# A change to a kernel

A Trainium2 kernel in raw Bass. Each change is traced through the code before it is run; then its result is given, and at the end why.

## The inputs

The reference program's inputs, by name, type and shape:

~~~text
r_x_dense: float32 [512, 13]
r_x_sparse: int32 [512, 26]
L0_rec_emb_tables: float32 [26, 12500, 32]
L0_rec_lin_tables: float32 [26, 12500]
L0_rec_W0: float32 [845, 1024]
L0_rec_b0: float32 [1024]
L0_rec_W1: float32 [1024, 512]
L0_rec_b1: float32 [512]
L0_rec_W2: float32 [512, 256]
L0_rec_b2: float32 [256]
L0_rec_Wout: float32 [256, 1]
L0_rec_bout: float32 [1]
~~~

## The kernel

This version passes the check below.

~~~python
from contextlib import ExitStack
import concourse.bass as bass
from concourse import mybir
ALU = mybir.AluOpType
ACT = mybir.ActivationFunctionType
AX = mybir.AxisListType
F32 = mybir.dt.float32
I32 = mybir.dt.int32
U8 = mybir.dt.uint8
P = 128
BLOCK = 32
BANK = 512
QUADS = 6
SLICES = QUADS + 1
TAIL_SLICE = QUADS
BLOCKS = 16
RING = 4
WHOLE = range(6)
QUARTERS = P // BLOCK
BY_ROW = ((4, 7), (4, 11), (4, 15))
LOADED = 32
BATCHES = len(BY_ROW) * P // LOADED
SP_ROWS = [(unit * P + a, n) for unit in range(3) for a, n in ((0, 32), (32, 32), (64, 32))]
ACT_ROWS = {2 * n + 1: [(n // 2 * P + 96 + n % 2 * 16, 16)] for n in range(6)}
def slice_order(b):
    early = [q for q in range(QUADS) if (q, b) in BY_ROW]
    return [TAIL_SLICE] + early + [q for q in range(QUADS) if q not in early]
def slices_before(b):
    return 1 + sum((q, b) in BY_ROW for q in range(QUADS))
def gather_order():
    order = [(TAIL_SLICE, 0)]
    for b in range(BLOCKS):
        if b % 2 == 1 and b != BLOCKS - 1:
            order.append((TAIL_SLICE, b // 2 + 1))
        order += [(q, b) for q in range(QUADS) if (q, b) not in BY_ROW]
    return order
def deepfm(nc, table, cyclic, first_slots, slots, single_slots, w0, w1, w2, dense_t, columns, spreads, out):
    rows, ROW = table.shape
    D = ROW - 1
    BATCH = out.shape[0]
    EXTRA = dense_t.shape[0]
    IN, H1 = w0.shape
    H2, H3 = w2.shape
    PAIR = P // 2
    TAIL = PAIR + EXTRA
    FEATURES = (IN - EXTRA) // D
    VOCAB = rows // FEATURES
    PAIRS = BLOCKS // 2
    FIRST = first_slots.shape[2]
    GATHERS = FIRST + slots.shape[2]
    ROW_BYTES = 4 * ROW
    M1, M2, M3 = H1 // P, H2 // P, H3 // P
    assert BATCH == BLOCKS * BLOCK and D == BLOCK and QUADS * P + TAIL == IN and H3 == 2 * P
    BOUT, SEL = 0, 1
    COLUMNS = columns.shape[1]
    with ExitStack() as ctx:
        def sb(name, shape, dt=F32):
            return ctx.enter_context(nc.sbuf_tensor(name, shape, dt))
        def ps(name, shape):
            return ctx.enter_context(nc.psum_tensor(name, shape, F32))
        def sem(name):
            return ctx.enter_context(nc.semaphore(name))
        slot = [sb("first_slot", [P, 2, FIRST], I32), sb("slot", [P, 2, GATHERS - FIRST], I32)]
        low = sb("low", [P, GATHERS])
        row_id = sb("row_id", [P, GATHERS], I32)
        single_slot = sb("single_slot", [BATCHES, 3, LOADED], I32)
        single_wrap = sb("single_wrap", [BATCHES, LOADED])
        single_wrapped = sb("single_wrapped", [BATCHES, LOADED])
        single_low = sb("single_low", [BATCHES, LOADED])
        first_byte = sb("first_byte", [BATCHES, LOADED], I32)
        quad_rows = sb("quad_rows", [P, QUADS, BLOCKS, ROW])
        pair_rows = sb("pair_rows", [P, PAIRS, ROW])
        x_t = sb("x_t", [P, SLICES, BATCH])
        w0_sb = sb("w0_sb", [P, SLICES, H1])
        w1_sb = sb("w1_sb", [P, M1, H2])
        w2_sb = sb("w2_sb", [P, M2, H3])
        col = sb("col", [P, COLUMNS])
        weight = sb("weight", [P, 1])
        warm = sb("warm", [1, 1])
        quad_squares = sb("quad_squares", [P, BLOCKS, QUADS, D])
        pair_squares = sb("pair_squares", [P, PAIRS, D])
        quad_sq = sb("quad_sq", [P, BLOCKS])
        pair_sq = sb("pair_sq", [P, PAIRS])
        quad_lin = sb("quad_lin", [P, BLOCKS])
        part = sb("part", [P, BLOCKS])
        pair_part = sb("pair_part", [P, PAIRS])
        emb_sum = sb("emb_sum", [P, BATCH])
        spread = sb("spread", [P, (H3 + H2 + H3) // QUARTERS])
        zero_row = sb("zero_row", [1, P])
        r1 = sb("r1", [P, BLOCKS, H1 // QUARTERS])
        r2 = sb("r2", [P, BLOCKS, H2 // QUARTERS])
        h1_t = sb("h1_t", [P, BLOCKS, M1, BLOCK])
        h2_t = sb("h2_t", [P, BLOCKS, M2, BLOCK])
        r3 = sb("r3", [P, BLOCKS, H3 // QUARTERS])
        dnn = sb("dnn", [P, BLOCKS])
        s_sq = sb("s_sq", [P, BATCH])
        probs = sb("probs", [1, BATCH])
        ps1 = ps("ps1", [P, M1 // 2, 2, BANK // 2])
        ps2 = ps("ps2", [P, M2 // 2, 2, BANK // 2])
        ps3 = ps("ps3", [P, M3, BANK // 2])
        ps_row = ps("ps_row", [P, BANK])
        slot_loaded = [sem(f"slot_loaded{n}") for n in range(2)]
        single_slot_loaded = sem("single_slot_loaded")
        single_step = sem("single_step")
        first_bytes_ready = sem("first_bytes_ready")
        row_landed = [sem(f"row_landed{n}") for n in range(len(BY_ROW))]
        col_loaded = sem("col_loaded")
        dense_loaded = sem("dense_loaded")
        w0_loaded = [sem(f"w0_loaded{k}") for k in range(SLICES)]
        w1_loaded = [sem(f"w1_loaded{k}") for k in range(2)]
        w2_loaded = sem("w2_loaded")
        warm_set = sem("warm_set")
        id_step = sem("id_step")
        ids_ready = sem("ids_ready")
        stored = sem("stored")
        weight_set = sem("weight_set")
        zeroed = sem("zeroed")
        zero_row_set = sem("zero_row_set")
        spread_loaded = sem("spread_loaded")
        opened = sem("opened")
        l1_biased = sem("l1_biased")
        l2_biased = sem("l2_biased")
        pair_gathered = [sem(f"pair_gathered{n}") for n in range(BLOCKS // 2)]
        gathered = [[sem(f"gathered{b}_{q}") for q in range(QUADS)] for b in range(RING)]
        x_ready = [sem(f"x_ready{b}") for b in range(BLOCKS)]
        l0_done = sem("l0_done")
        r1_ready = sem("r1_ready")
        h1_t_ready = sem("h1_t_ready")
        l1_done = sem("l1_done")
        r2_ready = sem("r2_ready")
        h2_t_ready = sem("h2_t_ready")
        l2_done = sem("l2_done")
        dnn_ready = sem("dnn_ready")
        emb_step = sem("emb_step")
        emb_ready = sem("emb_ready")
        squares_ready = sem("squares_ready")
        lin_ready = sem("lin_ready")
        pair_part_ready = sem("pair_part_ready")
        part_ready = sem("part_ready")
        part_full = sem("part_full")
        s_done = sem("s_done")
        s_sq_ready = sem("s_sq_ready")
        logit_done = sem("logit_done")
        probs_ready = sem("probs_ready")
        l0_whole = [ps1[:, 2 * n, :, :].rearrange("p a b -> p (a b)")[:, 0:H1 // QUARTERS] for n in range(2)]
        l0_split = [[ps1[:, 2 * n + half, 0, 0:P] for half in range(2)] for n in range(2)]
        def l0_halves(n):
            if n in WHOLE:
                return [l0_whole[n % 2][:, half * P:(half + 1) * P] for half in range(2)]
            return l0_split[n % 2]
        l1_out = ps2[:, 0, 0, 0:H2 // QUARTERS]
        l2_out = ps2[:, 1, 0, 0:H3 // QUARTERS]
        out_weight = spread[:, 0:H3 // QUARTERS]
        l1_bias = spread[:, H3 // QUARTERS:(H3 + H2) // QUARTERS]
        l2_bias = spread[:, (H3 + H2) // QUARTERS:]
        s_out = ps3[0:BLOCK, 0, 0:D]
        row_out = ps_row[0:1, 0:BLOCK]
        cols = [slice(b * BLOCK, (b + 1) * BLOCK) for b in range(BLOCKS)]
        block = ctx.enter_context(nc.Block())
        table_bytes = table.rearrange("a b -> (a b)").bitcast(U8)
        def fetch_rows(queue, engine, first, count):
            batch, at = divmod(first, LOADED)
            queue.wait_ge(first_bytes_ready, 1)
            _, bytes_ = nc.values_load_multi_w_load_instructions(
                first_byte[batch:batch + 1, at:at + count], engines=[engine], min_val=0,
                max_val=(rows - 1) * ROW_BYTES,
                skip_runtime_bounds_check_because="VectorE has clamped these rows into the table")
            for single, byte in enumerate(bytes_, first):
                unit, p = divmod(single, P)
                q, b = BY_ROW[unit]
                queue.dma_start(quad_rows[p:p + 1, q, b, :].bitcast(U8),
                                table_bytes[bass.ds(byte, ROW_BYTES)].rearrange("(a b) -> a b", a=1)
                                ).then_inc(row_landed[unit], 16)
        @block.sync
        def _(sp):
            sp.dma_start(slot[0][:], first_slots).then_inc(slot_loaded[0], 16)
            sp.dma_start(single_slot[:], single_slots).then_inc(single_slot_loaded, 16)
            sp.dma_start(slot[1][:], slots).then_inc(slot_loaded[1], 16)
            for first, count in SP_ROWS:
                fetch_rows(sp, mybir.EngineType.SP, first, count)
            whole = out.rearrange("(a b) -> a b", a=1)
            last = (BLOCKS - 1) * BLOCK
            sp.wait_ge(probs_ready, BLOCKS - 1)
            sp.dma_start(whole[:, 0:last], probs[:, 0:last]).then_inc(stored, 16)
            sp.wait_ge(probs_ready, BLOCKS)
            sp.dma_start(whole[:, last:], probs[:, last:]).then_inc(stored, 16)
            sp.wait_ge(stored, 32)
        @block.gpsimd
        def _(pool):
            def gather(done, dst, at):
                pool.indirect_dma_start(
                    out=dst, out_offset=None, in_=cyclic,
                    in_offset=bass.IndirectOffsetOnAxis(ap=row_id[:, at:at + 1], axis=0),
                ).then_inc(done, 16)
            pool.wait_ge(ids_ready, 1)
            for at, (k, b) in enumerate(gather_order()):
                if at == FIRST:
                    pool.wait_ge(ids_ready, 2)
                if k == TAIL_SLICE:
                    gather(pair_gathered[b], pair_rows[:, b, :], at)
                else:
                    if k == 0 and b >= RING:
                        pool.wait_ge(x_ready[b - RING], SLICES)
                    gather(gathered[b % RING][k], quad_rows[:, k, b, :], at)
        @block.vector
        def _(dve):
            nc.vector.memset(warm[:], 0.0).then_inc(warm_set, 1)
            nc.vector.memset(weight[:], 0.5).then_inc(weight_set, 1)
            nc.vector.memset(zero_row[:], 0.0).then_inc(zero_row_set, 1)
            def row_ids(piece, some):
                raw, second = slot[piece][:, 0, :], slot[piece][:, 1, :]
                dve.wait_ge(slot_loaded[piece], 16)
                nc.vector.scalar_tensor_tensor(low[:, some], raw, float(VOCAB - 1), second, ALU.min, ALU.add
                                               ).then_inc(id_step, 1)
                dve.wait_ge(id_step, piece + 1)
                nc.vector.scalar_tensor_tensor(row_id[:, some], second, -float(VOCAB), low[:, some], ALU.add, ALU.max
                                               ).then_inc(ids_ready, 1)
            row_ids(0, slice(0, FIRST))
            raw, row0, byte0 = (single_slot[:, n, :] for n in range(3))
            dve.wait_ge(single_slot_loaded, 16)
            nc.vector.tensor_scalar(single_wrap[:], raw, 0.0, float(VOCAB), ALU.is_lt, ALU.mult).then_inc(single_step, 1)
            nc.vector.scalar_tensor_tensor(single_low[:], raw, float(VOCAB - 1), row0, ALU.min, ALU.add
                                           ).then_inc(single_step, 1)
            dve.wait_ge(single_step, 2)
            nc.vector.tensor_tensor(single_wrapped[:], single_wrap[:], single_low[:], ALU.add).then_inc(single_step, 1)
            dve.wait_ge(single_step, 3)
            nc.vector.scalar_tensor_tensor(first_byte[:], single_wrapped[:], float(ROW_BYTES), byte0, ALU.mult, ALU.max
                                           ).then_inc(first_bytes_ready, 1)
            row_ids(1, slice(FIRST, GATHERS))
            nc.vector.memset(s_sq[:], 0.0).then_inc(zeroed, 1)
            def turn_quads(n, places):
                for i in places:
                    q = slice_order(n)[i]
                    if (q, n) in BY_ROW:
                        dve.wait_ge(row_landed[BY_ROW.index((q, n))], P * 16)
                    else:
                        before = sum((q, b) not in BY_ROW for b in range(n % RING, n, RING))
                        dve.wait_ge(gathered[n % RING][q], before * 16 + 16)
                    nc.vector.transpose(x_t[:, q, cols[n]], quad_rows[:, q, n, 0:D]
                                        ).then_inc(x_ready[n], 1)
            def sum_block(n):
                dve.wait_ge(x_ready[n], SLICES)
                nc.vector.tensor_reduce(emb_sum[:, cols[n]],
                                        x_t[:, 0:QUADS, cols[n]].rearrange("p q b -> p b q"),
                                        AX.X, ALU.add).then_inc(emb_step, 1)
                nc.vector.tensor_reduce(quad_lin[:, n:n + 1], quad_rows[:, :, n:n + 1, D].rearrange("p q n -> p n q"),
                                        AX.X, ALU.add).then_inc(lin_ready, 1)
                dve.wait_ge(emb_step, n + 1)
                nc.vector.tensor_tensor(emb_sum[0:PAIR, cols[n]], emb_sum[0:PAIR, cols[n]],
                                        x_t[0:PAIR, TAIL_SLICE, cols[n]], ALU.add).then_inc(emb_ready, 1)
            def finish_part(n):
                half, pair = n % 2, n // 2
                rows_ = slice(half * PAIR, (half + 1) * PAIR)
                dve.wait_ge(lin_ready, n + 1)
                dve.wait_ge(squares_ready, n + 1)
                nc.vector.scalar_tensor_tensor(part[:, n:n + 1], quad_sq[:, n:n + 1], -0.5, quad_lin[:, n:n + 1],
                                               ALU.mult, ALU.add).then_inc(part_ready, 1)
                if half == 0:
                    nc.vector.scalar_tensor_tensor(pair_part[:, pair:pair + 1], pair_sq[:, pair:pair + 1], -0.5,
                                                   pair_rows[:, pair, D:D + 1], ALU.mult, ALU.add
                                                   ).then_inc(pair_part_ready, 1)
                dve.wait_ge(part_ready, n + 1)
                dve.wait_ge(pair_part_ready, n // 2 + 1)
                nc.vector.tensor_tensor(part[rows_, n:n + 1], part[rows_, n:n + 1], pair_part[rows_, pair:pair + 1],
                                        ALU.add).then_inc(part_full, 1)
            def turn_pair(n):
                dve.wait_ge(pair_gathered[n // 2], 16)
                for h in range(2):
                    nc.vector.transpose(x_t[0:PAIR, TAIL_SLICE, cols[n + h]],
                                        pair_rows[h * PAIR:(h + 1) * PAIR, n // 2, 0:D]
                                        ).then_inc(x_ready[n + h], 1)
            turn_pair(0)
            turn_quads(0, range(1, SLICES))
            dve.wait_ge(spread_loaded, 16)
            dve.wait_ge(opened, 2)
            nc.vector.tensor_copy(l1_out, l1_bias).then_inc(l1_biased, 1)
            nc.vector.tensor_copy(l2_out, l2_bias).then_inc(l2_biased, 1)
            for n in range(BLOCKS):
                more = n + 1 < BLOCKS
                last = not more
                early = slices_before(n + 1)
                if early > 1:
                    turn_quads(n + 1, range(1, early))
                for part_ in range(4 if last else 2):
                    wide = H1 // QUARTERS // (4 if last else 2)
                    piece = slice(part_ * wide, (part_ + 1) * wide)
                    half = part_ // 2 if last else part_
                    dve.wait_ge(l0_done, 2 * n + half + 1)
                    nc.vector.tensor_scalar(r1[:, n, piece], l0_halves(n)[half][:, part_ * wide % P:part_ * wide % P + wide],
                                            0.0, None, ALU.max).then_inc(r1_ready, 1)
                    dve.wait_ge(r1_ready, 2 * n + part_ + 1)
                    nc.vector.transpose(h1_t[:, n, part_ * wide // BLOCK:(part_ + 1) * wide // BLOCK, :],
                                        r1[:, n, piece].rearrange("p (c i) -> p c i", i=BLOCK)
                                        ).then_inc(h1_t_ready, 1)
                if n > 0:
                    dve.wait_ge(dnn_ready, n)
                    nc.vector.tensor_copy(l2_out, l2_bias).then_inc(l2_biased, 1)
                    finish_part(n - 1)
                if more:
                    if n % 2 == 0 and n + 2 < BLOCKS:
                        turn_pair(n + 2)
                    turn_quads(n + 1, [early])
                sum_block(n)
                if more:
                    turn_quads(n + 1, [early + 1])
                dve.wait_ge(l1_done, n + 1)
                for part_ in range(2 if last else 1):
                    wide = H2 // QUARTERS // (2 if last else 1)
                    piece = slice(part_ * wide, (part_ + 1) * wide)
                    nc.vector.tensor_scalar(r2[:, n, piece], l1_out[:, piece], 0.0, None, ALU.max).then_inc(r2_ready, 1)
                    dve.wait_ge(r2_ready, n + part_ + 1)
                    nc.vector.transpose(h2_t[:, n, part_ * wide // BLOCK:(part_ + 1) * wide // BLOCK, :],
                                        r2[:, n, piece].rearrange("p (c i) -> p c i", i=BLOCK)
                                        ).then_inc(h2_t_ready, 1)
                if more:
                    nc.vector.tensor_copy(l1_out, l1_bias).then_inc(l1_biased, 1)
                    turn_quads(n + 1, [early + 2])
                else:
                    finish_part(n)
                dve.wait_ge(l2_done, n + 1)
                nc.vector.scalar_tensor_tensor(r3[:, n, :], l2_out, 0.0, out_weight, ALU.max, ALU.mult,
                                               accum_out=dnn[:, n:n + 1]).then_inc(dnn_ready, 1)
                if more:
                    turn_quads(n + 1, range(early + 3, SLICES))
        @block.tensor
        def _(pe):
            def quarter(weights, j):
                return weights.rearrange("p (c j i) -> p j c i", j=QUARTERS, i=BLOCK)[:, j]
            def in_quarter(ps_, j):
                return ps_[j * BLOCK:(j + 1) * BLOCK, :].rearrange("p (c i) -> p c i", i=BLOCK)
            def l0_slices(n, places):
                for i in places:
                    k = slice_order(n)[i]
                    rows_ = TAIL if k == TAIL_SLICE else P
                    if n == 0:
                        pe.wait_ge(w0_loaded[k], 16)
                    pe.wait_ge(x_ready[n], i + 1)
                    if n in WHOLE:
                        for j in range(QUARTERS):
                            mm = nc.tensor.matmul(in_quarter(l0_whole[n % 2], j), x_t[0:rows_, k, cols[n]],
                                                  quarter(w0_sb[0:rows_, k, :], j),
                                                  start=(i == 0), stop=(i == SLICES - 1), skip_group_check=True)
                        if i == SLICES - 1:
                            mm.then_inc(l0_done, 2)
                        continue
                    for half in range(2):
                        some = slice(half * M1 // 2, (half + 1) * M1 // 2)
                        for j in range(QUARTERS):
                            mm = nc.tensor.matmul(in_quarter(l0_halves(n)[half], j), x_t[0:rows_, k, cols[n]],
                                                  quarter(w0_sb[0:rows_, k, :], j)[:, some],
                                                  start=(i == 0), stop=(i == SLICES - 1), skip_group_check=True)
                        if i == SLICES - 1:
                            mm.then_inc(l0_done, 1)
            def open_sums():
                pe.wait_ge(zero_row_set, 1)
                for out_ in (l1_out, l2_out):
                    width = out_.shape[1]
                    for j in range(QUARTERS):
                        mm = nc.tensor.matmul(out_[j * BLOCK:(j + 1) * BLOCK, :], zero_row[:, 0:BLOCK],
                                              zero_row[:, 0:width], start=True, stop=False, skip_group_check=True)
                    mm.then_inc(opened, 1)
            def l1_all(n):
                pe.wait_ge(l1_biased, n + 1)
                for c in range(M1):
                    if n == 0 and c % (M1 // 2) == 0:
                        pe.wait_ge(w1_loaded[c // (M1 // 2)], 16)
                    turned = M1 // (4 if n == BLOCKS - 1 else 2)
                    if c % turned == 0:
                        pe.wait_ge(h1_t_ready, 2 * n + c // turned + 1)
                    for j in range(QUARTERS):
                        mm = nc.tensor.matmul(in_quarter(l1_out, j), h1_t[:, n, c, :],
                                              quarter(w1_sb[:, c, :], j), start=False, stop=(c == M1 - 1),
                                              skip_group_check=True)
                mm.then_inc(l1_done, 1)
            def l2_all(n):
                pe.wait_ge(l2_biased, n + 1)
                if n == 0:
                    pe.wait_ge(w2_loaded, 16)
                turned = M2 // (2 if n == BLOCKS - 1 else 1)
                for c in range(M2):
                    if c % turned == 0:
                        pe.wait_ge(h2_t_ready, n + c // turned + 1)
                    for j in range(QUARTERS):
                        mm = nc.tensor.matmul(in_quarter(l2_out, j), h2_t[:, n, c, :],
                                              quarter(w2_sb[:, c, :], j), start=False, stop=(c == M2 - 1),
                                              skip_group_check=True)
                mm.then_inc(l2_done, 1)
            def sum_features(n):
                pe.wait_ge(emb_ready, n + 1)
                nc.tensor.matmul(s_out, col[:, SEL:SEL + BLOCK], emb_sum[:, cols[n]], start=True, stop=True
                                 ).then_inc(s_done, 1)
            def logits(n):
                if n > 0:
                    pe.wait_ge(probs_ready, n)
                pe.wait_ge(part_full, n + 1)
                nc.tensor.matmul(row_out, part[:, n:n + 1], col[:, SEL:SEL + BLOCK],
                                 start=True, stop=False, skip_group_check=True)
                pe.wait_ge(s_sq_ready, n + 1)
                nc.tensor.matmul(row_out, weight[:], s_sq[:, cols[n]], start=False, stop=False,
                                 skip_group_check=True)
                pe.wait_ge(dnn_ready, n + 1)
                nc.tensor.matmul(row_out, dnn[:, n:n + 1], col[:, SEL:SEL + BLOCK],
                                 start=False, stop=True, skip_group_check=True).then_inc(logit_done, 1)
            open_sums()
            pe.wait_ge(dense_loaded, 16)
            pe.wait_ge(col_loaded, 16)
            pe.wait_ge(weight_set, 1)
            l0_slices(0, range(SLICES))
            for n in range(BLOCKS):
                more = n + 1 < BLOCKS
                early = slices_before(n + 1)
                if more:
                    l0_slices(n + 1, range(early))
                l1_all(n)
                if more:
                    l0_slices(n + 1, range(early, early + 2))
                if n > 0:
                    logits(n - 1)
                sum_features(n)
                l2_all(n)
                if more:
                    l0_slices(n + 1, range(early + 2, SLICES))
            logits(BLOCKS - 1)
        @block.scalar
        def _(act):
            act.wait_ge(slot_loaded[0], 16)
            act.dma_start(x_t[PAIR:TAIL, TAIL_SLICE, :], dense_t).then_inc(dense_loaded, 16)
            act.dma_start(w0_sb[0:TAIL, TAIL_SLICE, :], w0[QUADS * P:IN, :]).then_inc(w0_loaded[TAIL_SLICE], 16)
            act.dma_start(col[:], columns).then_inc(col_loaded, 16)
            for k in range(QUADS):
                act.dma_start(w0_sb[:, k, :], w0[k * P:k * P + P, :]).then_inc(w0_loaded[k], 16)
            act.dma_start(spread[:], spreads).then_inc(spread_loaded, 16)
            w1_rows = w1.rearrange("(m p) n -> p m n", p=P)
            half = M1 // 2
            for n in range(2):
                act.dma_start(w1_sb[:, n * half:(n + 1) * half, :], w1_rows[:, n * half:(n + 1) * half, :]
                              ).then_inc(w1_loaded[n], 16)
            act.dma_start(w2_sb[:], w2.rearrange("(m p) n -> p m n", p=P)).then_inc(w2_loaded, 16)
            def sigmoid(n):
                act.wait_ge(logit_done, n + 1)
                nc.scalar.activation(probs[:, cols[n]], row_out, ACT.Sigmoid,
                                     bias=col[0:1, BOUT:BOUT + 1]).then_inc(probs_ready, 1)
            act.wait_ge(warm_set, 1)
            nc.scalar.activation(warm[:], warm[:], ACT.Sigmoid)
            act.wait_ge(col_loaded, 16)
            for n in range(BLOCKS):
                act.wait_ge(x_ready[n], SLICES)
                if n % 2 == 0:
                    nc.scalar.activation(pair_squares[:, n // 2, :], pair_rows[:, n // 2, 0:D], ACT.Square,
                                         accum_out=pair_sq[:, n // 2:n // 2 + 1])
                nc.scalar.activation(quad_squares[:, n], quad_rows[:, :, n, 0:D], ACT.Square,
                                     accum_out=quad_sq[:, n:n + 1]).then_inc(squares_ready, 1)
                if n == 0:
                    for first, count in ACT_ROWS.get(n, []):
                        fetch_rows(act, mybir.EngineType.Activation, first, count)
                    act.wait_ge(zeroed, 1)
                else:
                    sigmoid(n - 1)
                act.wait_ge(s_done, n + 1)
                nc.scalar.activation(s_sq[0:BLOCK, cols[n]], s_out, ACT.Square).then_inc(s_sq_ready, 1)
                for first, count in ACT_ROWS.get(n, []) if n > 0 else []:
                    fetch_rows(act, mybir.EngineType.Activation, first, count)
            sigmoid(BLOCKS - 1)
def kernel(r_x_dense, r_x_sparse, L0_rec_emb_tables, L0_rec_lin_tables, L0_rec_W0, L0_rec_b0,
           L0_rec_W1, L0_rec_b1, L0_rec_W2, L0_rec_b2, L0_rec_Wout, L0_rec_bout):
    import numpy as np
    import concourse.bacc as bacc
    from concourse.bass_utils import run_bass_kernel_spmd
    emb, lin = np.asarray(L0_rec_emb_tables), np.asarray(L0_rec_lin_tables)
    features, vocab, d = emb.shape
    batch = r_x_sparse.shape[0]
    per_quad = P // BLOCK
    blocks = batch // BLOCK
    table = np.concatenate([emb, lin[:, :, None]], axis=2).reshape(features * vocab, d + 1)
    def by_gather(x):
        x = x.reshape(blocks, BLOCK, features).transpose(0, 2, 1)
        columns = []
        for k, b in gather_order():
            if k == TAIL_SLICE:
                columns.append(x[2 * b:2 * b + 2, QUADS * per_quad:, :].reshape(P))
            else:
                columns.append(x[b, k * per_quad:(k + 1) * per_quad, :].reshape(P))
        return np.stack(columns, axis=1)
    first_row = np.broadcast_to(np.arange(0, features * vocab, vocab, dtype=np.int32), (batch, features))
    second_copy = 2 * first_row + np.int32(vocab)
    slots = np.stack([by_gather(np.asarray(r_x_sparse)), by_gather(second_copy)], axis=1)
    first = 2 * QUADS + 2
    cyclic = np.concatenate([table.reshape(features, vocab, d + 1)] * 2, axis=1).reshape(2 * features * vocab, d + 1)
    def by_row(x):
        x = x.reshape(blocks, BLOCK, features).transpose(0, 2, 1)
        return np.concatenate([x[b, q * per_quad:(q + 1) * per_quad, :].reshape(P) for q, b in BY_ROW])
    row_bytes = 4 * (d + 1)
    single_slots = np.stack([by_row(np.asarray(r_x_sparse)).reshape(BATCHES, LOADED),
                             by_row(first_row).reshape(BATCHES, LOADED),
                             by_row(first_row * np.int32(row_bytes)).reshape(BATCHES, LOADED)], axis=1)
    def spread(x):
        return np.repeat(np.asarray(x).reshape(-1, per_quad, BLOCK).transpose(1, 0, 2).reshape(per_quad, -1), BLOCK, axis=0)
    bout = np.broadcast_to(np.asarray(L0_rec_bout).reshape(1, 1), (P, 1))
    sel = np.tile(np.eye(BLOCK, dtype=np.float32), (per_quad, per_quad))
    columns = np.concatenate([bout, sel], axis=1)
    dense = np.asarray(r_x_dense)
    arrays = {
        "table": table, "cyclic": cyclic, "first_slots": slots[:, :, :first], "slots": slots[:, :, first:], "single_slots": single_slots,
        "w0": np.concatenate([np.asarray(L0_rec_W0), np.asarray(L0_rec_b0)[None, :]], axis=0),
        "w1": np.asarray(L0_rec_W1), "w2": np.asarray(L0_rec_W2),
        "dense_t": np.concatenate([dense.T, np.ones((1, batch), dense.dtype)], axis=0), "columns": columns,
        "spreads": np.concatenate([spread(L0_rec_Wout), spread(L0_rec_b1), spread(L0_rec_b2)], axis=1),
    }
    arrays = {k: np.ascontiguousarray(a) for k, a in arrays.items()}
    nc = bacc.Bacc("TRN2", target_bir_lowering=False, num_devices=1)
    args = [nc.dram_tensor(k, a.shape, mybir.dt.from_np(a.dtype), kind="ExternalInput").ap()
            for k, a in arrays.items()]
    out = nc.dram_tensor("out", (batch,), F32, kind="ExternalOutput").ap()
    deepfm(nc, *args, out)
    r = run_bass_kernel_spmd(nc, [arrays], core_ids=[0])
    return r.results[0]["out"]
~~~

## The check

Each version is built for the chip and then run in the instruction-level simulator with its race detector on. The run must end, and the outputs must be finite and agree with the reference within bounds. A version can fail by a data race, a semaphore race, a deadlock, NaN or inf, wrong values, a read of memory that it has not written, or a refusal by the build. The simulator fills memory that was never written with NaN and refuses most reads of bytes that still belong to an earlier tile.

## Change 1, to the kernel above

~~~diff
--- before.py
+++ after.py
@@ -15,6 +15,7 @@
 TAIL_SLICE = QUADS
 BLOCKS = 16
 RING = 4
+FILLED = range(4, 15)
 WHOLE = range(6)
 QUARTERS = P // BLOCK
 BY_ROW = ((4, 7), (4, 11), (4, 15))
@@ -328,12 +329,17 @@
                 return weights.rearrange("p (c j i) -> p j c i", j=QUARTERS, i=BLOCK)[:, j]
             def in_quarter(ps_, j):
                 return ps_[j * BLOCK:(j + 1) * BLOCK, :].rearrange("p (c i) -> p c i", i=BLOCK)
+            def fill(n, k):
+                nc.tensor.matmul(ps1[0:BLOCK, 2 * (n % 2), 1, 0:P], x_t[:, k, cols[n]], w0_sb[:, k, 0:P],
+                                 start=True, stop=True, skip_group_check=True)
             def l0_slices(n, places):
                 for i in places:
                     k = slice_order(n)[i]
                     rows_ = TAIL if k == TAIL_SLICE else P
                     if n == 0:
                         pe.wait_ge(w0_loaded[k], 16)
+                    if n in FILLED and i >= SLICES - 3:
+                        fill(n, slice_order(n)[i - 1])
                     pe.wait_ge(x_ready[n], i + 1)
                     if n in WHOLE:
                         for j in range(QUARTERS):
@@ -420,6 +426,9 @@
                 l2_all(n)
                 if more:
                     l0_slices(n + 1, range(early + 2, SLICES))
+                if n + 2 == BLOCKS:
+                    fill(n + 1, 0)
+                    fill(n + 1, 0)
             logits(BLOCKS - 1)
         @block.scalar
         def _(act):
~~~

### Trace

1. The diff by hunks.
 - Hunk 1 adds `FILLED = range(4, 15)`.
 - Hunk 2 adds `fill(n, k)`. This is a `start=True` matmul into `ps1[0:BLOCK, 2 * (n % 2), 1, 0:P]`, reading `x_t` and `w0_sb`. `l0_slices` calls it at places 4, 5 and 6, before the `x_ready` wait.
 - Hunk 3 adds two `fill(n + 1, 0)` calls in trip n = 14. No semaphore, tensor or increment is added.

2. Geometry. The innermost pair of `ps1` is 2 × 256 fp32, or 2048 bytes, so each value of its second index is one bank. `l0_whole` is 256 columns of bank 0 or 2, since `H1 // QUARTERS` gives 256. `l0_split[n][half]` is columns 0..127 of bank 2n + half. `fill` writes columns 256..383 of bank 0 for even n and bank 2 for odd n, on partitions 0..31. It shares no bytes with either sum, but it has the same bank and quadrant as the j = 0 part of the whole sum and of half 0 of the split one.

3. Operands. The stationary operand is 128 × 32, the moving one 128 × 128, and the output is 32 × 128 in fp32 PSUM. TensorE may read SBUF and write PSUM this way. The output fits within one bank.

4. Is any operand unwritten? For place i = 4 the helper reads `slice_order(n)[3]`. `TAIL_SLICE` is at place 0, so places 3, 4 and 5 always name full 128-partition slices. The preceding trip waited for `x_ready[n]` ≥ i, which covers place i - 1, even when the places are split over several calls. `w0_loaded[k]` was waited for in block 0. For `fill(15, 0)`, all seven slices have been waited for. The reads are safe.

5. Could a fill during blocks 4..14 meet a VectorE read of an older sum? Block 6 reuses the bank of block 4. Before block 6 begins in trip 5, `l1_all(4)` has waited for `h1_t_ready` ≥ 10, which follows both reads of block 4. Block 5 uses the other bank pair. The sum of block 6 has not yet raised `l0_done`, so VectorE is not reading it. These fills are ordered against the readers.

6. What does `start=True` do to the open sum? Take n = 4, which is in `WHOLE`. Place 0 starts the four quarters in bank 0, and places 1, 2 and 3 accumulate. Before place 4, `fill(4, slice_order(4)[3])` runs. The Trainium skill's PSUM page says a first matmul clears the written bits over the whole 2 KiB bank for each quadrant it writes, whatever columns it names, and that later non-start matmuls overwrite where bits are clear. The bits for quadrant 0, columns 0..255, are therefore cleared.

7. The next matmul is the place-4 one, with `start=(i == 0)` false. For j = 0 it overwrites the sum of places 0..3. A fill before place 5 clears the bits again, and so does one before place 6. The j = 0 quarter ends up holding only place 6. `skip_group_check=True` changes neither the flags nor this arithmetic. Quarters j = 1..3 are other quadrants and keep their sums.

8. A middle trip, n = 9. `l0_halves(9)[0]` is bank 2, and the fill goes to bank 2, so half 0 of quadrant 0 loses places 0..5. Half 1 is in bank 3 and survives. At n = 14, half 0 in bank 0 suffers the same. Block 15 is outside `FILLED`, and its sum is complete.

9. Does the loss reach the output? Quadrant 0 is read into `r1`, transposed into `h1_t` and used by `l1_all`. The lost terms include the tail slice, which holds the dense features and the ones row carrying b0. The values stay finite, but hidden units in blocks 4..14 are wrong.

10. The trailing fills. `l0_done` reaches 31 after half 0 of block 15 and 32 after half 1. VectorE may then read bank 2, quadrant 0, and no PE wait holds back `fill(15, 0)`. The bytes are disjoint, and cleared bits leave data intact, but the bank × quadrant is shared without order. That is a possible bank conflict. Whether accesses overlap in time depends on the pace of half 1.

11. Progress: fills add no wait and no increment, and `logits(15)` follows unchanged, so no hang arises.

12. Weighing. The lost partial sums occur on every schedule from block 4 onward. The bank conflict at block 15 comes second, because it depends on overlap or on bank-wide detection. The forecast is finite wrong values, with the bank conflict as the rival.

Verdict before the run: it gives wrong values (chance of passing: 8 in 100).

### Result

The version failed with a data race.

~~~text
PsumBankConflict: PSUM bank conflict (core 0): DVE READ(ps1) and the earlier PE WRITE(ps1) both use PSUM bank 2, partitions 0-31, and nothing orders them: the earlier instruction is PE instruction #1548 and engine DVE is only synchronized with PE instructions through #1542.
Prior Instruction I-3786 :  PE Matmult out=[dt.float32@ps1_set+1280:[[2048, 32], [1, 128]]] in=[dt.float32@w0_sb_set:[[7168, 128], [1, 128]], dt.float32@x_t_set+480:[[3584, 128], [1, 32]]] start_tensor_calc=True stop_tensor_calc=True tile_size=(128, 32) tile_position=(0, 0) 
Current Instruction I-1922 : DVE TensorScalarPtr wait:S[l0_done]>=31 out=[dt.float32@r1_set+3840:[[4096, 128], [1, 64]]] in=[dt.float32@ps1_set+1024:[[2048, 128], [1, 64]], 0] op0=AluOpType.max reverse0=False op1=AluOpType.bypass reverse1=False apply_transpose=False is_tensor_scalar_addr=False is_scalar_tensor_tensor=False is_tensor_tensor_scan=False negate_second_output=False  update:S[r1_ready]++1
~~~

## Trying a fix

Step 10 found it: PE #1548, at `ps1`+1280, is the second `fill(15, 0)`; VectorE's read at +1024 waits `l0_done` ≥ 31, reaching only #1542. Fills need a bank and quadrant no sum uses, curing steps 6–8 too. `ps3` partitions 96–127 qualify; `s_out` occupies only 0–31.

~~~diff
--- before.py
+++ after.py
@@ -331,5 +331,5 @@
                 return ps_[j * BLOCK:(j + 1) * BLOCK, :].rearrange("p (c i) -> p c i", i=BLOCK)
             def fill(n, k):
-                nc.tensor.matmul(ps1[0:BLOCK, 2 * (n % 2), 1, 0:P], x_t[:, k, cols[n]], w0_sb[:, k, 0:P],
+                nc.tensor.matmul(ps3[P - BLOCK:P, 1, 0:P], x_t[:, k, cols[n]], w0_sb[:, k, 0:P],
                                  start=True, stop=True, skip_group_check=True)
             def l0_slices(n, places):
~~~

No engine reads `ps3` partitions 96–127, and `start=True` there clears bits only in that quadrant, so the open sums of blocks 4..14 survive. ScalarE reads `s_out` in partitions 0–31 of that bank, so the risk is a bank-wide check; the message names partitions, which argues against it. The output stays 32 × 128, within `ps3`, and its start at 96 matches the j = 3 quarter. No wait, increment or allocation is added. Chance of passing: 91 in 100.

The patched version passed the check.

The run confirms that fills into `ps3` partitions 96–127 pass; it was not run on a chip. This cures the race and, by steps 6–8, the cleared sums, though those values were never compared on the failing version. No fill is given up and no wait added. "Fills need a bank and quadrant no sum uses" is too strong: for the race, ordering the trailing fills after the reads would do.

## Why change 1 failed

The rule comes from the message and from the Trainium skill's PSUM page: two engines on one bank and quadrant must be ordered, even at disjoint columns. Before the change, in `ps1` only half 1 of each of blocks 6 to 15 followed that block's releasing matmul, in another bank, and an earlier block's bank was used by a later block only after `l1_all` had waited for `h1_t_ready`. On a chip, overlapping accesses would raise PSUM_COLLISION and could corrupt the read.

The trace in hindsight. Step 12 went wrong. It ranked the race second "because it depends on overlap or on bank-wide detection". Step 10 had already shown that "no PE wait holds back `fill(15, 0)`", but closed on whether accesses "overlap in time". The check runs a race detector that asks for an ordering, and the run stopped there before any values were compared. The wait for 31, with the fills issued after that increment, decided it on the printed lines.

Steps 6 to 8 hold by the skill's PSUM page, but the failing version's values were not run to a comparison.

To carry over. When a matmul is added after the one that releases a PSUM reader, check whether its bank and quadrant are the reader's, even at other columns. If nothing orders the pair, rank that race ahead of wrong values in a check that stops on races.
